# A change to a kernel

A Trainium2 kernel in raw Bass. Each change is traced through the code before it is run; then its result is given, and at the end why.

## The inputs

From the reference program:

~~~python
kernel_name = 'mk_conv_attn_hybrid_d4_conv_nhwc128_r2_65a61b'
~~~

The reference program's inputs, by name, type and shape:

~~~text
x: float32 [2, 32, 32, 64]
L0_conv_w_in: float32 [256, 64]
L0_conv_conv_w: float32 [128, 1, 3, 3]
L0_conv_conv_b: float32 [128]
L0_conv_x_proj_w: float32 [4, 40, 128]
L0_conv_dt_w: float32 [4, 128, 8]
L0_conv_dt_b: float32 [4, 128]
L0_conv_A_logs: float32 [512, 16]
L0_conv_Ds: float32 [512]
L0_conv_ln_w: float32 [128]
L0_conv_ln_b: float32 [128]
L0_conv_w_out: float32 [64, 128]
L1_conv_Wf: float32 [64, 64]
L1_conv_bf: float32 [64]
L1_conv_Wi: float32 [64, 64]
L1_conv_bi: float32 [64]
L1_conv_Wd: float32 [64, 64]
L1_conv_bd: float32 [64]
L1_conv_A_real: float32 [32, 7, 7]
L1_conv_A_imag: float32 [32, 7, 7]
L1_conv_B_real: float32 [32, 7, 7]
L1_conv_B_imag: float32 [32, 7, 7]
L2_attn_w_in: float32 [384, 64]
L2_attn_w_out: float32 [64, 128]
L2_attn_b_out: float32 [64]
L2_attn_ln_w: float32 [64]
L2_ffn_router_w: float32 [64, 8]
L2_ffn_router_b: float32 [8]
L2_ffn_expert_w: float32 [8, 64, 64]
L2_ffn_expert_b: float32 [8, 64]
L3_attn_v_matrix: float32 [4, 8, 1, 64, 64]
L3_attn_q_matrix: float32 [4, 8, 1, 64, 64]
L3_ffn_sigma: float32 [16]
L3_ffn_phi: float32 [2048, 16]
L3_ffn_M_u: float32 [4, 3, 64, 64]
L3_ffn_M_phi_plus: float32 [4, 16, 64, 64]
L3_ffn_M_phi_minus: float32 [4, 16, 64, 64]
L3_ffn_log_weights: float32 [4]
L3_ffn_gumbel: float32 [4]
~~~

## The kernel

This version passes the check below. Parts that the changes do not touch are left out, as marked.

~~~python
from contextlib import ExitStack
import numpy as np
import concourse.bass as bass
from concourse import mybir
F32 = mybir.dt.float32
F32R = mybir.dt.float32r
ALU = mybir.AluOpType
ACT = mybir.ActivationFunctionType
AX = mybir.AxisListType
ADD, SUB, MUL, MAX, MIN = ALU.add, ALU.subtract, ALU.mult, ALU.max, ALU.min
P = 128
B, H, W, C = 2, 32, 32, 64
L = H * W
HALF = L // 2
DI, NS, RANK = 128, 16, 8
DIRS = (1, 2, 3, 0)
ND = len(DIRS)
GROUPS = DI // (P // NS)
UNITS = ND * B * GROUPS
PER = B * GROUPS
C2 = C // 2
KK = 49
T2 = 16
HEADS, DH = 4, 32
QKV = 3 * HEADS * DH
TILES = 8
UN = TILES * B
E = 8
LAYERS, LH = 4, 8
KF = 16
TAPS = 3
TOE = 2 * HALF + 1
SPANS = ((0, 64), (64, 128), (128, 256), (256, 512))
LOG_RATE_MAX, STEP_MIN = 69.0, 1e-28
_o = 0
CONST = {}
# ... lines 37 to 40 left out
NCONST = _o
V_CONVB, V_D, V_LNW, V_LNB, V_BF, V_BI, V_BD, NVEC = 0, 1, 5, 6, 7, 9, 11, 13
R_BOUT, R_LNW, R_RB, R_LW, R_GU, NROW = 0, 64, 128, 136, 140, 144
STEPS = {
# ... lines 45 to 52 left out
def wait(engine, sem, value):
    if isinstance(value, int) and value <= 0:
        return
    engine.wait_ge(sem, value)
def program(nc, x_cm, consts, vec, rows, sel_c, w_in, conv_w, w_dt, w_bc, par, w_out, w_gate, ab, dft,
            w_qv, w_k, w_attn, w_router, w_expert, b_expert, v_t, q_t, phi, sigma, m_phi, m_u, out):
    with ExitStack() as ctx:
        def sb(name, shape, dtype=F32):
            return ctx.enter_context(nc.sbuf_tensor(name, shape, dtype))
        sems = {}
        def sig(name):
            if name not in sems:
                sems[name] = ctx.enter_context(nc.semaphore(name))
            return sems[name]
        steps_made = {engine: 0 for engine in STEPS}
        def step_of(name):
            return next((engine, names.index(name) + 1) for engine, names in STEPS.items() if name in names)
        def reach(name):
            engine, value = step_of(name)
            steps_made[engine] += 1
            assert steps_made[engine] == value, name
            return sig(engine + "_steps")
        def after(name):
            engine, value = step_of(name)
            return sig(engine + "_steps"), value
        ps = ctx.enter_context(nc.psum_tensor("ps", [P, 8, HALF], F32))
        def banks(a, n=2):
            return ps[:, a:a + n, :].rearrange("p a n -> p (a n)")
        cst = sb("cst", [P, NCONST])
        vecs = sb("vecs", [P, NVEC])
        rowb = sb("rowb", [P, NROW])
# ... lines 84 to 86 left out
        tok = sb("tok", [P, TILES, P])
        def con(name):
            return cst[:, CONST[name][0]:CONST[name][1]]
        ident = con("ident")
        sel = sb("sel", [P, 8, P], F32R)
# ... lines 92 to 95 left out
        AREA = 36 * L + KF
        area = sb("area", [P, AREA])
        cut = [0]
        def take(n):
            a = cut[0]
            cut[0] += n
            assert cut[0] <= AREA, cut
            return area[:, a:a + n]
# ... lines 104 to 106 left out
        decay = take(2 * L).rearrange("p (s n) -> p s n", s=2)
        drive = take(4 * L).rearrange("p (s n) -> p s n", s=4)
        state = take(8 * L).rearrange("p (s n) -> p s n", s=8)
        tz, ta, te, tw = take(L), take(L), take(L), take(L)
        ysum = (tz, ta)
        tu = tok[:].rearrange("p j n -> p (j n)")
        high = lambda t: t.bitcast(F32R)
        spec = take(2 * L).rearrange("p (r n) -> p r n", r=4)
        ai2, bi2 = (take(L).rearrange("p (r n) -> p r n", r=2) for _ in range(2))
        w_all = take(ND * 3 * P).rearrange("p (k a m) -> p k a m", k=ND, a=3)
        w_now = take(3 * P).rearrange("p (a m) -> p a m", a=3)
        x_norm = state[:, 0, :]
        response = drive[:, 0, :], drive[:, 1, :]
        sel_in = drive[:, 2, :]
        w_dt_sb = drive[0:RANK, 3, :].rearrange("p (a k m) -> p a k m", a=2, k=ND)
        w_front = state[:, 2:4, :].rearrange("p s n -> p (s n)")[:, 0:11 * DI]
        w_taps, w_in_sb = w_front[:, 0:9 * DI], w_front[:, 9 * DI:]
        convw_b = state[:, 4:6, :].rearrange("p s n -> p (s n)")[:, 0:9 * DI]
        ab_sb = state[0:2 * KK, 4:6, :].rearrange("p s n -> p (s n)")[:, 9 * DI:9 * DI + P].rearrange(
            "p (f m) -> p f m", f=2)
        dft_sb = state[:, 6:8, :]
        cut[0] = 0
        xn1, sp_f, sp_i, sp_r, sp_a, sp_x, sp_d, sp_o, sp_v, sp_m, sp_n, sp_s = (take(L) for _ in range(12))
        cut[0] = 0
        toep = take(KF * TOE).rearrange("p (k n) -> p k n", k=KF)
# ... lines 132 to 137 left out
        cut[0] = KF * TOE
# ... lines 139 to 141 left out
        cut[0] = tail
# ... lines 143 to 149 left out
        cut[0] = tail
# ... lines 151 to 155 left out
        cut[0] = KF * TOE + 4 * L
# ... lines 157 to 161 left out
        cut[0] = later
# ... lines 163 to 166 left out
        cut[0] = tail
# ... lines 168 to 175 left out
        small = sb("small", [P, 352])
# ... lines 177 to 183 left out
        phi_dram = nc.dram_tensor("phi_scaled", [2 * KF, 640], F32)
        def chainer(engine, sem):
            count = [0]
            def link(ins, hold=True):
                count[0] += 1
                ins.then_inc(sem, 1)
                if hold:
                    engine.wait_ge(sem, count[0])
            return link
        HEAD = 8
        def scan_loop(engine, slot):
            for s in range(HEAD):
                slot(0, s)
            with engine.Fori(0, ND - 1) as k:
                for s in range(HEAD, PER):
                    slot(k, s)
                for s in range(HEAD):
                    slot(k + 1, s)
            for s in range(HEAD, PER):
                slot(ND - 1, s)
        def split_slot(k, s):
            b, i = divmod(s, GROUPS)
            return B * k + b, b, i
        def following(k, b):
            return (k, 1) if b == 0 else (k + 1, 0)
        def ends(k, b):
            return isinstance(k, int) and k == ND - 1 and b == B - 1
        POOL_COLS = 160
        def recurrence(engine, link, cols):
            def pairs(t):
                return t.rearrange("p (r n) -> p r n", r=2)[:, :, cols]
            width = cols.stop - cols.start
            f, i, r, x, d, o, v, m, n = (pairs(t) for t in (sp_f, sp_i, sp_r, sp_x, sp_d, sp_o, sp_v, sp_m, sp_n))
            s, lg = pairs(sp_s), pairs(sp_a)
            def both(t):
                return t.unsqueeze(1).broadcast_to([P, 2, width])
            def tt(out, a, b, op, hold=True):
                link(engine.tensor_tensor(out, a, b, op), hold)
            engine.wait_ge(sig("gates_out"), 3)
            tt(m, both(spec[:, 2, cols]), x, MUL, False)
            tt(n, bi2[:, :, cols], x[:, ::-1, :], MUL, False)
            tt(v, r, lg, ADD)
            tt(m, m, n, ADD, False)
            engine.wait_ge(sig("gates_out"), 5)
            tt(v, v, i, MUL, False)
            tt(d, both(spec[:, 0, cols]), f, MUL, False)
            tt(o, ai2[:, :, cols], f, MUL)
            tt(v, v, m, MUL)
            for level in range(4):
                tt(m, d, v, MUL, False)
                tt(n, o, v[:, ::-1, :], MUL)
                tt(m, m, n, ADD)
                tt(v, v, m, ADD, level == 3)
                if level < 3:
                    tt(s[:, 0, :], d[:, 0, :], d[:, 1, :], ADD, False)
                    tt(s[:, 1, :], o[:, 0, :], o[:, 1, :], MUL, False)
                    tt(n, d, d, MUL)
                    tt(o, o, both(s[:, 0, :]), MUL, False)
                    tt(d, n, both(s[:, 1, :]), ADD)
        def units(t):
            return t.rearrange("p (u c) -> p u c", u=UN)
        def over(t, n):
            return t.unsqueeze(2).broadcast_to([P, t.shape[1], n])
# ... lines 247 to 249 left out
        def norm_dve(dve, link, n, src, dst):
            for u in range(UN):
                ins = dve.bn_stats(bn[:, u, :], units(src)[:, u, :])
            link(ins)
            dve.tensor_tensor(st_sum, bn[:, :, 1], bn[:, :, 4], ADD)
            link(dve.tensor_tensor(st_dif, bn[:, :, 1], bn[:, :, 4], SUB), False)
            link(dve.tensor_tensor(st_var, bn[:, :, 2], bn[:, :, 5], ADD))
            link(dve.tensor_tensor(st_dif, st_dif, st_dif, MUL))
            dve.scalar_tensor_tensor(st_var, st_dif, C / 4, st_var, MUL, ADD).then_inc(sig("norm_var"), 1)
            link(dve.scalar_tensor_tensor(units(ln_c), over(st_sum, C), -0.5, units(src), MUL, ADD))
            dve.wait_ge(sig("norm_rstd"), n)
            dve.tensor_tensor(units(dst), units(ln_c), over(st_rstd, C), MUL).then_inc(sig("normed"), 1)
        def norm_act(act, link, n):
            act.wait_ge(sig("norm_var"), n)
            link(act.activation(st_rstd, st_var, ACT.Ln, bias=eps5[:], scale=1.0 / C))
            act.activation(st_rstd, st_rstd, ACT.Exp, scale=-0.5).then_inc(sig("norm_rstd"), 1)
        def filtered(engine, k, a, s):
            wait(engine, sig("convolved"), 2 * k + s + 1)
            if s == 0 and (not isinstance(k, int) or k >= 2):
                engine.wait_ge(sig("mixed"), k - 1)
            b = 0 if engine is nc.scalar else 1
            dst, src = filt[64 * s:64 * s + 64, a, b, :], banks(2 + 2 * s)[64 * b:64 * b + 64]
            if b == 0:
                engine.activation(dst, src, ACT.Copy).then_inc(sig("filtered_0"), 1)
            else:
                engine.tensor_copy(dst, src).then_inc(sig("filtered_1"), 1)
        def filter_loop(engine, split_rows):
            def pair_of(k0, more):
                for a in range(2):
                    for s in range(2):
                        filtered(engine, k0 + a, a, s)
                    if more:
                        split_rows(k0 + 2 + a, a)
            pair_of(0, True)
            with engine.Fori(1, KF // 2 - 1) as pair:
                pair_of(2 * pair, True)
            pair_of(KF - 2, False)
        def copy_g(engine, l, copy, src):
            b = 0 if engine is nc.vector else 1
            engine.wait_ge(sig("g_done"), l + 1)
            own = slice(64 * b, 64 * b + 64)
            extra = () if b == 0 else (ACT.Copy,)
            for row in range(2):
                at = slice(64 * row, 64 * row + 64)
                copy(g_two[at, b, at], src[own, own], *extra)
            copy(g_sb[own, own], src[own, own], *extra).then_inc(sig(f"g_ready_{b}"), 1)
        block = ctx.enter_context(nc.Block())
        @block.sync
        def _(sp):
            def load(name, dst, src):
                sp.dma_start(dst, src).then_inc(sig(name), 16)
            load("x_in", x_res[:], x_cm)
            load("w_in_in", w_in_sb, w_in)
# ... lines 303 to 319 left out
            def restack(n, b):
                for what, (ready, parts) in enumerate((("delta_split", (ta, te)), ("u_split", (tu, tw)))):
                    wait(sp, sig(ready), n + 1)
                    if what == 0:
                        wait(sp, sig("steps_spread"), GROUPS * (n - 1))
                    for part, src in enumerate(parts):
                        for half in range(2):
                            sp.dma_start(stack[64 * part:64 * part + 64, b, what, half, :].bitcast(F32),
                                         src[64 * half:64 * half + 64]).then_inc(sig("stacked"), 16)
# ... lines 329 to 355 left out
        def _(pool):
# ... lines 357 to 359 left out
            pool.memset(eps8[:], 1e-8)
            pool.memset(eps5[:], 1e-5).then_inc(sig("eps_set"), 1)
            pool.wait_ge(sig("w_in_in"), 16)
            pool.wait_ge(sig("conv_w_in"), 16)
            pool.tensor_tensor(w_taps.rearrange("p (t d) -> p t d", t=9), w_in_sb[:, 0:DI].unsqueeze(1).broadcast_to([P, 9, DI]),
                               convw_b.rearrange("p (t d) -> p t d", t=9), MUL).then_inc(sig("taps_ready"), 1)
            pool.memset(sig_sb[:, 1:2], 0.25).then_inc(sig("quarter"), 1)
            pool.wait_ge(sig("quarter"), 1)
            pool.wait_ge(sig("sigma_in"), 16)
            pool.wait_ge(sig("phi_in"), 16)
            link(pool.tensor_tensor(sig_sb[:, 2:3], sig_sb[:, 0:1], sig_sb[:, 1:2], ALU.pow))
            pool.tensor_scalar(phi_sb, phi_sb, sig_sb[:, 2:3], None, MUL).then_inc(sig("phi_scaled"), 1)
            def rest(n):
                wait(pool, sig("w_rest"), n + 1)
                pool.tensor_tensor(te, te, tw, ADD).then_inc(sig("rest_ready"), 1)
            def low(n):
                wait(pool, sig("delta_high"), n + 1)
                pool.tensor_tensor(high(te), tz, ta, SUB).then_inc(sig("delta_split"), 1)
            def slot(k, s):
                n, b, i = split_slot(k, s)
                if i == 0:
                    wait(pool, sig("c_ready"), n + 1)
                wait(pool, sig("scanned"), GROUPS * n + i + 1)
                pool.tensor_tensor(state[:, i % 8, :], state[:, i % 8, :], c_rep[:, b, :],
                                   MUL).then_inc(sig("weighed"), 1)
                if i == 5 and not ends(k, b):
                    rest(n + 1)
                if i == 7 and not ends(k, b):
                    low(n + 1)
            rest(0)
            low(0)
            scan_loop(pool, slot)
            recurrence(pool, link, slice(HALF - POOL_COLS, HALF))
            pool.sem_inc(sig("pool_recurred"), 1)
            def of_span(g):
                return w_seg.rearrange("p k (g e) -> p k g e", g=4)[:, :, g, :]
            pool.wait_ge(*after("attn_done"))
            for i in range(4):
                plus, minus = (m_in[:, i % 2, s].rearrange("p (k e) -> p k e", k=KF) for s in range(2))
                pool.wait_ge(sig("m_weighted"), 2 * (i + 1))
                ins = pool.tensor_tensor(of_span(3 - i), plus, minus, ADD)
                if i:
                    link(ins)
                    ins = pool.tensor_tensor(of_span(3 - i), of_span(3 - i), of_span(4 - i), ADD)
# ... lines 404 to 415 left out
            def weights(k, a):
                if not isinstance(k, int) or k >= 2:
                    pool.wait_ge(sig("mixed"), k - 1)
                pool.tensor_copy(w_work[:, a:a + 1, :], w_seg[:, bass.ds(k, 1), :]).then_inc(sig("w_work_set"), 1)
# ... lines 420 to 426 left out
        def _(act):
# ... lines 428 to 431 left out
            link(act.activation(small[:, 4:5], small[:, 3:4], ACT.Ln, bias=eps5[:]))
            act.activation(small[:, 5:6], small[:, 4:5], ACT.Exp, scale=-0.5).then_inc(sig("gn_rstd"), 1)
            act.wait_ge(sig("gn_out"), 1)
            for b in range(B):
                own = slice(64 * b, 64 * b + 64)
                act.activation(pads[b][own, 1:33, 1:33], x_norm[own].rearrange("p (h w) -> p h w", h=H),
                               ACT.Copy).then_inc(sig("x_high"), 1)
            act.wait_ge(sig("taps_ready"), 1)
            act.activation(front_hl[:, 0, :], w_front, ACT.Copy).then_inc(sig("front_high"), 1)
            act.wait_ge(sig("w_dt_done"), 1)
            act.activation(w_all[:, :, 0, :], ps[:, 6, :].rearrange("p (a m) -> p a m", a=ND),
                           ACT.Copy).then_inc(sig("w_dt_ready"), 1)
            act.wait_ge(sig("par_min"), 1)
            act.activation(par_sb[:, :, 0:16], par_sb[:, :, 0:16], ACT.Exp).then_inc(sig("par_exp"), 1)
            def set_weights(k):
                act.activation(w_now.unsqueeze(1), w_all[:, bass.ds(k, 1), :, :],
                               ACT.Copy).then_inc(sig("w_now_set"), 1)
                act.activation(bias_now[:].unsqueeze(1), par_sb[:, bass.ds(k, 1), 16:17],
                               ACT.Copy).then_inc(sig("bias_set"), 1)
            def set_rates(k):
                wait(act, sig("decayed"), PER * k)
                act.activation(par_now[:].unsqueeze(1), par_sb[:, bass.ds(k, 1), 0:16],
                               ACT.Copy).then_inc(sig("rates_set"), 1)
            def soft(n, k, b, step):
                if step == "z":
                    wait(act, sig("projected"), 3 * n + 1)
                    wait(act, sig("stacked"), 128 * n)
                    wait(act, sig("bias_set"), k + 1)
                    act.activation(tz, banks(6), ACT.Identity, bias=bias_now[:]).then_inc(sig("tz_ready"), 1)
                    act.activation(ta, banks(6), ACT.Abs, bias=bias_now[:]).then_inc(sig("abs_ready"), 1)
                elif step == "exp":
                    wait(act, sig("abs_ready"), n + 1)
                    act.activation(te, ta, ACT.Exp, scale=-1.0).then_inc(sig("exp_ready"), 1)
                elif step == "one_plus":
                    wait(act, sig("exp_ready"), n + 1)
                    act.activation(tw, te, ACT.Identity, bias=1.0).then_inc(sig("w_ready"), 1)
                elif step == "log":
                    wait(act, sig("w_ready"), n + 1)
                    act.activation(ta, tw, ACT.Ln).then_inc(sig("log_ready"), 1)
                elif step == "rest":
                    wait(act, sig("log_ready"), n + 1)
                    act.activation(tw, tw, ACT.Identity, bias=1.0, scale=-1.0).then_inc(sig("w_rest"), 1)
                elif step == "b":
                    wait(act, sig("projected"), 3 * n + 2)
                    act.activation(b_rep[:, b, :], banks(6), ACT.Copy).then_inc(sig("b_ready"), 1)
                elif step == "delta":
                    wait(act, sig("delta_ready"), n + 1)
                    act.activation(high(ta), tz, ACT.Copy).then_inc(sig("delta_high"), 1)
                elif step == "u":
                    wait(act, sig("u_ready"), n + 1)
                    act.activation(high(tu), tw, ACT.Copy).then_inc(sig("u_high"), 1)
                elif step == "c":
                    wait(act, sig("projected"), 3 * n + 3)
                    act.activation(c_rep[:, b, :], banks(6), ACT.Copy).then_inc(sig("c_ready"), 1)
            soft_at = {2: ["z"], 3: ["exp"], 4: ["one_plus"], 5: ["log"], 6: ["rest", "b"], 8: ["delta"],
                       9: ["u"], 10: ["c"]}
            def slot(k, s):
# ... lines 489 to 493 left out
                act.activation(decay[:, i % 2, :], banks(0), ACT.Exp,
                               scale=par_now[:, i:i + 1]).then_inc(sig("decayed"), 1)
                nk, nb = following(k, b)
                for step in soft_at.get(i, []) if not ends(k, b) else []:
                    soft(n + 1, nk, nb, step)
                if i == 4:
                    pk, pb = (k - 1, 1) if b == 0 else (k, 0)
                    if not isinstance(pk, int) or 0 <= pk < ND - 1:
                        wait(act, sig("summed"), 4 * n)
                        act.activation(xs[:, pb, bass.ds(pk, 1), :], banks(4).unsqueeze(1),
                                       ACT.Copy).then_inc(sig("y_free"), 1)
                if s == 12 and not (isinstance(k, int) and k == ND - 1):
                    set_weights(k + 1)
# ... lines 507 to 514 left out
            act.wait_ge(sig("vecs_in"), 16)
            def conv_out(b):
                act.wait_ge(sig("conv_done"), b + 1)
                act.activation(xs[:, b, 3, :], banks(0), ACT.Silu,
                               bias=vecs[:, V_CONVB:V_CONVB + 1]).then_inc(sig("xc_ready"), 1)
            def gate_out(b):
                act.wait_ge(sig("z_done"), b + 1)
                act.activation(z_gate[:, b, :], banks(6), ACT.Silu).then_inc(sig("z_ready"), 1)
            conv_out(0)
            gate_out(0)
            act.preload_act_table_set("natural_log_exp_and_others")
            for step in ("z", "exp", "one_plus", "log", "rest", "b"):
                soft(0, 0, 0, step)
            act.wait_ge(sig("spec_done"), 1)
            act.activation(spec[:, 0:2, :], ps[:, 2:4, :], ACT.Copy)
            act.activation(spec[:, 2:4, :], ps[:, 4:6, :], ACT.Copy, scale=0.1).then_inc(sig("spec_out"), 1)
            act.wait_ge(sig("spec_out"), 1)
            act.activation(response[0], spec[:, 0:2, :].rearrange("p r n -> p (r n)"),
                           ACT.Square).then_inc(sig("spec_sq"), 1)
            act.wait_ge(sig("phi_out"), 16)
            for step in ("delta", "u"):
                soft(0, 0, 0, step)
            act.wait_ge(sig("mag_sq"), 1)
            mag, scale, scale_b = response[0][:, 0:HALF], response[1][:, 0:HALF], response[1][:, HALF:L]
            link(act.activation(scale, mag, ACT.Ln, bias=eps8[:]))
            link(act.activation(mag, scale, ACT.Exp, scale=0.5))
            act.activation(scale_b, mag, ACT.Ln, bias=eps8[:])
            link(act.activation(scale, mag, ACT.Exp, scale=-1.0))
            act.activation(scale, scale, ACT.Ln, bias=1.0).then_inc(sig("scale_logs"), 1)
            soft(0, 0, 0, "c")
            act.wait_ge(sig("scale_sum"), 1)
            act.activation(scale, scale, ACT.Exp, scale=-1.0).then_inc(sig("scale_exp"), 1)
            act.wait_ge(sig("sel_in"), 16)
            act.activation(sel[:].rearrange("p v m -> p (v m)"), sel_in, ACT.Copy).then_inc(sig("sel_ready"), 1)
            act.wait_ge(*after("pick_logits"))
            act.activation(small[:, 40:44], small[:, 36:40], ACT.Exp, bias=small[:, 45:46]).then_inc(reach("pick_exp"), 1)
            for dst, r in ((bi2, 3), (ai2, 1)):
                if r == 1:
                    act.wait_ge(sig("spec_ready"), 1)
                act.activation(dst[:, 0, :], spec[:, r, :], ACT.Copy, scale=-1.0)
                act.activation(dst[:, 1, :], spec[:, r, :], ACT.Copy)
            act.preload_act_table_set("silu_and_others")
            conv_out(1)
            gate_out(1)
            act.preload_act_table_set("natural_log_exp_and_others")
            act.sem_inc(sig("y_free"), 1)
            scan_loop(act, slot)
            squares = (te, tw)
            for b in range(B):
                act.wait_ge(sig("y_centered"), b + 1)
                act.activation(squares[b], ysum[b], ACT.Square).then_inc(sig("y_squares"), 1)
            for b in range(B):
                act.wait_ge(sig("y_var"), b + 1)
                link(act.activation(squares[b], banks(4 + 2 * b), ACT.Ln, bias=eps5[:]))
                act.activation(squares[b], squares[b], ACT.Exp, scale=-0.5).then_inc(sig("y_rstd"), 1)
            for b in range(B):
                act.wait_ge(sig("y_normed"), b + 1)
                act.activation(ysum[b], ysum[b], ACT.Identity, bias=vecs[:, V_LNB:V_LNB + 1],
                               scale=vecs[:, V_LNW:V_LNW + 1]).then_inc(sig("y_affine"), 1)
            act.wait_ge(sig("gn_var"), 2)
            link(act.activation(small[:, 4:5], small[:, 3:4], ACT.Ln, bias=eps5[:]))
            act.activation(small[:, 5:6], small[:, 4:5], ACT.Exp, scale=-0.5).then_inc(sig("gn_rstd"), 1)
            def pairs(t):
                return t.rearrange("p (r n) -> p r n", r=2)
# ... lines 579 to 583 left out
            link(act.activation(sp_a, sp_a, ACT.Exp, scale=-1.0))
            act.activation(sp_a, sp_a, ACT.Ln, bias=1.0).then_inc(sig("gates_out"), 1)
            act.wait_ge(sig("gates_done"), 2)
            act.activation(sp_x, banks(6), ACT.Copy).then_inc(sig("gates_out"), 2)
# ... lines 588 to 594 left out
            act.preload_act_table_set("natural_log_exp_and_others")
            def to_tokens(n, dst, first=2):
                act.wait_ge(sig("turned"), n)
                act.activation(dst, banks(first), ACT.Copy).then_inc(sig("turned_out"), 1)
            to_tokens(1, tok_flat)
            norm_act(act, link, 1)
# ... lines 601 to 608 left out
            act.wait_ge(*after("q_shifted"))
            act.activation(q_e, q_e, ACT.Exp).then_inc(reach("q_exp"), 1)
            act.wait_ge(*after("k_turned"))
            act.activation(k_tok, ps[:, 4:8, :].rearrange("p a n -> p (a n)"), ACT.Copy).then_inc(reach("k_tok_ready"), 1)
# ... lines 613 to 617 left out
            act.wait_ge(*after("r_shifted"))
            act.activation(gates[:, 0:P], gates[:, 0:P], ACT.Exp).then_inc(reach("r_exp"), 1)
            for i in range(4):
                act.wait_ge(sig(f"m_in_{i % 2}"), 16 * (i // 2 + 1))
                act.wait_ge(*after("picked"))
                for s in range(2):
                    at = 56 + 4 * s + i
                    act.activation(m_in[:, i % 2, s], m_in[:, i % 2, s], ACT.Copy,
                                   scale=small[:, at:at + 1]).then_inc(sig("m_weighted"), 1)
            act.wait_ge(*after("g_turned"))
            act.activation(gates[:, 5 * P:6 * P], ps[:, 3, 0:P], ACT.Copy).then_inc(reach("g_t_ready"), 1)
# ... lines 629 to 632 left out
            for l in range(LAYERS):
# ... lines 634 to 637 left out
                if l == 0:
                    act.wait_ge(sig("ar_in"), 16)
                    for i in range(4):
                        act.activation(ar_in[:, i, :], ar_in[:, i, :], ACT.Copy,
                                       scale=small[:, 56 + i:57 + i]).then_inc(sig("ar_weighted"), 1)
                if l < LAYERS - 1:
                    copy_g(act, l + 1, act.activation, ps[:, 7, 0:P])
# ... lines 645 to 653 left out
            def toep_high(k, a):
                if not isinstance(k, int) or k >= 2:
                    act.wait_ge(sig("convolved"), 2 * k - 2)
                act.activation(toep_hl[:, a, 0:1, :], toep[:, bass.ds(k, 1), :], ACT.Copy).then_inc(sig("toep_high"), 1)
# ... lines 658 to 668 left out
        def _(dve):
            link = chainer(dve, sig("dve_step"))
            pair_ps = ps[:, 7, 0:2]
            def group_norm(x, n):
                for h in range(2):
                    link(dve.bn_stats(small[:, 8 + 6 * h:14 + 6 * h], x[:, h * HALF:(h + 1) * HALF]))
                dve.bn_aggr(small[:, 0:2], small[:, 8:20]).then_inc(sig("gn_stats"), 1)
                dve.wait_ge(sig("gn_pair"), n)
                link(dve.tensor_copy(small[:, 20:22], pair_ps))
                link(dve.tensor_tensor(small[:, 2:3], small[:, 0:1], small[:, 20:21], SUB))
                dve.scalar_tensor_tensor(small[:, 3:4], small[:, 2:3], small[:, 2:3], small[:, 21:22],
                                         MUL, ADD).then_inc(sig("gn_var"), 1)
                dve.wait_ge(sig("gn_rstd"), n)
            dve.wait_ge(sig("x_in"), 16)
            group_norm(x_res, 1)
            dve.tensor_scalar(x_norm, x_res[:], small[:, 20:21], small[:, 5:6], SUB, MUL).then_inc(sig("gn_out"), 1)
            for b in range(B):
                own, other = slice(64 * b, 64 * b + 64), slice(64 * (1 - b), 64 * (1 - b) + 64)
                dve.wait_ge(sig("x_high"), b + 1)
                dve.tensor_tensor(pads[b][other, 1:33, 1:33], x_norm[own].rearrange("p (h w) -> p h w", h=H),
                                  pads[b][own, 1:33, 1:33].bitcast(F32), SUB).then_inc(sig("x_low"), 1)
            dve.wait_ge(sig("front_high"), 1)
            dve.tensor_tensor(front_hl[:, 1, :], w_front, front_hl[:, 0, :].bitcast(F32), SUB).then_inc(sig("front_low"), 1)
            dve.wait_ge(sig("par_in"), 16)
            rates = par_sb[:, :, 0:16]
            dve.tensor_scalar(rates, rates, LOG_RATE_MAX, None, MIN).then_inc(sig("par_min"), 1)
            dve.wait_ge(sig("par_exp"), 1)
            dve.tensor_scalar(rates, rates, -1.0, None, MUL).then_inc(sig("par_neg"), 1)
            dve.wait_ge(sig("vecs_in"), 16)
            link(dve.tensor_reduce(small[:, 24:25], vecs[:, V_D:V_D + 4], AX.X, ADD))
            link(dve.tensor_scalar(small[:, 26:28], vecs[:, V_BF:V_BF + 2], 2.0, None, ADD))
            def finish_soft(n, k, b, step):
                if step == 0:
                    wait(dve, sig("tz_ready"), n + 1)
                    wait(dve, sig("log_ready"), n + 1)
                    dve.scalar_tensor_tensor(tz, tz, STEP_MIN, ta, MAX, ADD).then_inc(sig("soft_sum"), 1)
                elif step == 1:
                    wait(dve, sig("soft_sum"), n + 1)
                    wait(dve, sig("rest_ready"), n + 1)
                    dve.tensor_tensor(tz, tz, te, ADD).then_inc(sig("delta_ready"), 1)
                elif step == 2:
                    wait(dve, sig("delta_ready"), n + 1)
                    dve.tensor_tensor(tw.unsqueeze(1), tz.unsqueeze(1),
                                      xs[:, b, bass.ds(k, 1), :], MUL).then_inc(sig("u_ready"), 1)
                elif step == 3:
                    wait(dve, sig("u_high"), n + 1)
                    dve.tensor_tensor(high(tw), tw, tu, SUB).then_inc(sig("u_split"), 1)
            def drive_unit(n, b, i):
                if i == 0:
                    wait(dve, sig("b_ready"), n + 1)
                wait(dve, sig("drives_spread"), GROUPS * n + i + 1)
                wait(dve, sig("scanned"), GROUPS * n + i - 3)
                dve.tensor_tensor(drive[:, i % 4, :], banks(2), b_rep[:, b, :], MUL).then_inc(sig("driven"), 1)
            def slot(k, s):
                n, b, i = split_slot(k, s)
# ... lines 724 to 737 left out
            def outputs(b):
                dve.wait_ge(sig("summed"), 4 * (B * (ND - 1) + b + 1))
                dve.scalar_tensor_tensor(ysum[b], xs[:, b, 3, :], small[:, 24:25], banks(4),
                                         MUL, ADD).then_inc(sig("y_last"), 1)
            def scan_orders(b):
                dve.wait_ge(sig("xc_ready"), b + 1)
                nat = xs[:, b, 3, :]
                turned_grid = nat.rearrange("p (h w) -> p w h", h=H)
                dve.tensor_copy(xs[:, b, 0, :].rearrange("p (w h) -> p w h", w=W), turned_grid)
                dve.tensor_copy(xs[:, b, 1, :], nat[:, ::-1])
                dve.tensor_copy(xs[:, b, 2, :].rearrange("p (w h) -> p w h", w=W),
                                turned_grid[:, ::-1, ::-1]).then_inc(sig("orders_ready"), 1)
            scan_orders(0)
            dve.wait_ge(sig("orders_ready"), 1)
            for step in range(3):
                finish_soft(0, 0, 0, step)
            pair_sum = lambda t: dve.tensor_tensor(t[:, 0:HALF], t[:, 0:HALF], t[:, HALF:L], ADD)
            dve.wait_ge(sig("spec_sq"), 1)
            pair_sum(response[0]).then_inc(sig("mag_sq"), 1)
            finish_soft(0, 0, 0, 3)
            dve.wait_ge(sig("scale_logs"), 1)
            pair_sum(response[1]).then_inc(sig("scale_sum"), 1)
            logits, peak, probs, hard = small[:, 36:40], small[:, 44:45], small[:, 40:44], small[:, 48:52]
            rank = con("rank")
            dve.wait_ge(sig("rows_in"), 16)
            dve.wait_ge(sig("consts_in"), 16)
            link(dve.tensor_tensor(logits, rowb[:, R_LW:R_LW + 4], rowb[:, R_GU:R_GU + 4], ADD))
            link(dve.tensor_reduce(peak, logits, AX.X, MAX))
            dve.tensor_scalar(small[:, 45:46], peak, -1.0, None, MUL).then_inc(reach("pick_logits"), 1)
            dve.wait_ge(*after("pick_exp"))
            link(dve.tensor_reduce(peak, probs, AX.X, ADD))
            link(dve.reciprocal(peak, peak))
            link(dve.tensor_scalar(probs, probs, peak, None, MUL))
            link(dve.tensor_reduce(peak, probs, AX.X, MAX))
            link(dve.tensor_scalar(hard, probs, peak, None, ALU.is_equal))
            link(dve.tensor_tensor(hard, hard, rank[:, 4:8], MUL))
            link(dve.tensor_reduce(peak, hard, AX.X, MAX))
            link(dve.tensor_scalar(hard, hard, peak, None, ALU.is_equal))
            link(dve.tensor_tensor(hard, hard, probs, SUB))
            link(dve.tensor_tensor(small[:, 56:60], hard, probs, ADD))
            dve.tensor_scalar(small[:, 60:64], small[:, 56:60], con("sign"), None, MUL).then_inc(reach("picked"), 1)
            dve.wait_ge(sig("scale_exp"), 1)
            for r in range(2):
                ins = dve.scalar_tensor_tensor(spec[:, r, :], response[1][:, 0:HALF], 0.95, spec[:, r, :], MUL, MUL)
            ins.then_inc(sig("spec_ready"), 1)
            scan_orders(1)
            dve.wait_ge(sig("z_done"), 2)
            drive_unit(0, 0, 0)
            scan_loop(dve, slot)
            outputs(1)
            dve.wait_ge(sig("y_free"), B * (ND - 1) + 1)
            for b in range(B):
                y = ysum[b]
                grid = y.rearrange("p (h w) -> p h w", h=H)
                turned = xs[:, b, 0, :].rearrange("p (w h) -> p h w", w=W)
                turned_back = xs[:, b, 2, :].rearrange("p (w h) -> p h w", w=W)[:, ::-1, ::-1]
                link(dve.tensor_tensor(grid, grid, turned, ADD))
                link(dve.tensor_tensor(y, y, xs[:, b, 1, ::-1], ADD))
                dve.tensor_tensor(grid, grid, turned_back, ADD).then_inc(sig("y_ready"), 1)
            for b in range(B):
                dve.wait_ge(sig("y_mean"), b + 1)
                dve.tensor_tensor(ysum[b], ysum[b], banks(2 * b), SUB).then_inc(sig("y_centered"), 1)
            for b in range(B):
                dve.wait_ge(sig("y_rstd"), b + 1)
# ... lines 802 to 807 left out
            group_norm(x_res, 2)
            dve.tensor_scalar(xn1, x_res[:], small[:, 20:21], small[:, 5:6], SUB, MUL).then_inc(sig("gn_out"), 1)
            recurrence(dve, link, slice(0, HALF - POOL_COLS))
            dve.sem_inc(sig("dve_recurred"), 1)
# ... lines 812 to 818 left out
            link(dve.tensor_reduce(small[:, 128:129], ps[:, 4:8, :].rearrange("p a n -> p (a n)"), AX.X, MAX))
            dve.tensor_scalar(small[:, 129:130], small[:, 128:129], -1.0, None, MUL).then_inc(reach("k_max"), 1)
            q_heads = qv[:, :, 0:P].rearrange("p u (h d) -> p u h d", h=HEADS)
            q_st = small[:, 136:200]
# ... lines 823 to 825 left out
            link(dve.tensor_reduce(q_st.rearrange("p (u h) -> p u h", u=UN), q_heads, AX.X, MAX))
            dve.tensor_tensor(q_sh, q_heads, q_rep, SUB).then_inc(reach("q_shifted"), 1)
            dve.wait_ge(*after("q_exp"))
            link(dve.tensor_reduce(q_st, q_e.rearrange("p (g d) -> p g d", d=DH), AX.X, ADD))
# ... lines 830 to 834 left out
            dve.wait_ge(*after("ctx_done"))
            dve.tensor_tensor(ctx_m, ps[:, 4, 0:P], con("heads"), MUL).then_inc(reach("ctx_ready"), 1)
            dve.wait_ge(*after("mix_done"))
            dve.tensor_scalar(mix_m, ps[:, 5, 0:C], small[:, 131:132], None, MUL).then_inc(reach("mix_ready"), 1)
            def row(col, n=C):
                return rowb[:, col:col + n].unsqueeze(1).broadcast_to([P, UN, n])
# ... lines 841 to 853 left out
            link(dve.tensor_reduce(top, lg, AX.X, MAX))
            dve.tensor_tensor(lg, lg, over(top, E), SUB).then_inc(reach("r_shifted"), 1)
            dve.wait_ge(*after("r_exp"))
            def first_best(dst, src, best):
                link(dve.tensor_reduce(best, src, AX.X, MAX))
                link(dve.tensor_tensor(dst, src, over(best, E), ALU.is_equal))
                link(dve.tensor_tensor(dst, dst, ranks, MUL))
                link(dve.tensor_reduce(den, dst, AX.X, MAX))
                link(dve.tensor_tensor(dst, dst, over(den, E), ALU.is_equal))
# ... lines 863 to 871 left out
            for u in range(UN):
# ... lines 873 to 876 left out
                if u >= 1:
                    dve.wait_ge(sig("weighted"), u)
                    dve.tensor_reduce(units(xn)[:, u - 1, :], prod[:, (u - 1) % 2, :].rearrange(
                        "p (e c) -> p c e", e=E), AX.X, ADD).then_inc(sig("expert_sum"), 1)
                    dve.wait_ge(sig("expert_sum"), u)
            dve.wait_ge(sig("weighted"), UN)
# ... lines 883 to 912 left out
            def toep_low(k, a):
                dve.wait_ge(sig("toep_high"), k + 1)
                dve.tensor_tensor(toep_hl[:, a, 1:2, :], toep[:, bass.ds(k, 1), :],
                                  toep_hl[:, a, 0:1, :].bitcast(F32), SUB).then_inc(sig("toep_low"), 1)
# ... lines 917 to 925 left out
            def half(ap, h):
                return ap[:, h * HALF:(h + 1) * HALF]
            def pair_mean(n):
                pe.wait_ge(sig("gn_stats"), n)
                pe.matmul(ps[:, 7, 0:2], con("pair"), small[:, 0:2], start=True, stop=True).then_inc(sig("gn_pair"), 1)
# ... lines 931 to 937 left out
            def convolution(b, h):
                for t in range(9):
                    dy, dx = divmod(t, 3)
                    for part in range(2):
                        mm = pe.matmul(ps[:, h, :], front_hl[:, part, t * DI:(t + 1) * DI],
                                       pads[b][:, 16 * h + dy:16 * h + dy + 16, dx:dx + W],
                                       start=(t + part == 0), stop=(t + part == 9))
                if h == 1:
                    mm.then_inc(sig("conv_done"), 1)
            def gate(b):
                for h in range(2):
                    for part in range(2):
                        mm = pe.matmul(ps[:, 6 + h, :], front_hl[:, part, 10 * DI:11 * DI],
                                       pads[b][:, 16 * h + 1:16 * h + 17, 1:1 + W], start=(part == 0), stop=(part == 1))
                mm.then_inc(sig("z_done"), 1)
            def project(n, k, b, what, h):
                if h == 0:
                    if what == 0:
                        wait(pe, sig("w_now_set"), k + 1)
                        wait(pe, sig("c_ready"), n)
                    else:
                        wait(pe, sig(("abs_ready", "b_ready")[what - 1]), n + 1)
                mm = pe.matmul(ps[:, 6 + h, :].unsqueeze(1), w_now[:, what, :],
                               xs[:, b, bass.ds(k, 1), h * HALF:(h + 1) * HALF], start=True, stop=True)
                if h == 1:
                    mm.then_inc(sig("projected"), 1)
            def spread(n, b, i):
                u = GROUPS * n + i
                if i == 0:
                    wait(pe, sig("stacked"), 128 * (n + 1))
                j, v = i % 4, i // 4
                for what, used, spread_out in ((1, "driven", "drives_spread"), (0, "decayed", "steps_spread")):
                    wait(pe, sig(used), u)
                    for h in range(2):
                        mm = pe.matmul(ps[:, 2 * what + h, :], sel[:, 4 * (j % 2) + v, :],
                                       stack[:, b, what, j // 2, h * HALF:(h + 1) * HALF],
                                       start=True, stop=True)
                    mm.then_inc(sig(spread_out), 1)
            def sum_states(n, b, v, h, free=None):
                if h == 0:
                    wait(pe, sig("weighed"), GROUPS * n + 4 * v + 4)
                    if v == 0:
                        free()
                for j in range(4):
                    mm = pe.matmul(ps[32 * j:32 * j + 32, 4 + h, :], red[:, v, :],
                                   state[:, (4 * v + j) % 8, h * HALF:(h + 1) * HALF],
                                   start=(v == 0), stop=(v == 3))
                if h == 1:
                    mm.then_inc(sig("summed"), 1)
# ... lines 987 to 990 left out
                def free():
                    if ends(k, b):
                        pe.wait_ge(sig("y_last"), 1)
                    else:
                        wait(pe, sig("y_free"), n + 1)
# ... lines 996 to 1068 left out
            def turn(src, bank):
                for j in range(TILES):
                    mm = pe.transpose(ps[:, bank + j // 4, (j % 4) * P:(j % 4 + 1) * P], src(j), ident)
                mm.then_inc(sig("turned"), 1)
            def tile(t):
                return lambda j: t[:, j * P:(j + 1) * P]
# ... lines 1075 to 1236 left out
    def part(name):
        return c[:, CONST[name][0]:CONST[name][1]]
# ... lines 1239 to 1242 left out
    sel = np.stack([(p[:, None] % 64 - 8 * v) == p[None, :] // NS for v in range(8)], 1).astype(np.float32)
# ... lines 1244 to 1259 left out
def layouts(i):
    two = lambda a: np.concatenate([a, a], 0)
    d = list(DIRS)
    def blocks(a):
        out = np.zeros((B, C) + a.shape[1:-1] + (B, a.shape[-1]), np.float32)
        for b in range(B):
            out[b, ..., b, :] = a
        return out.reshape((P,) + a.shape[1:-1] + (B * a.shape[-1],))
    def heads(a):
        return a.reshape(LAYERS, 4, 2, C, C).transpose(2, 4, 0, 1, 3).reshape(P, LAYERS, 4, C)
    w_qkv = i["L2_attn_w_in"].T
    consts, sel, dft = constants()
# ... lines 1272 to 1276 left out
    for col, name in ((V_BF, "bf"), (V_BI, "bi"), (V_BD, "bd")):
        vec[:, col:col + 2] = np.tile(i["L1_conv_" + name].reshape(2, C2).T, (4, 1))
# ... lines 1279 to 1319 left out
_OUT = ((P, TILES * P), "float32")
def kernel(**inputs):
    import concourse.bacc as _bacc
    from concourse.bass_utils import run_bass_kernel_spmd as _run
    arrays = {f"in_{k}_dram": np.ascontiguousarray(v) for k, v in
              layouts({k: np.asarray(v) for k, v in inputs.items()}).items()}
    nc = _bacc.Bacc("TRN2", target_bir_lowering=False, num_devices=1)
    args = [nc.dram_tensor(k, a.shape, mybir.dt.from_np(a.dtype), kind="ExternalInput").ap()
            for k, a in arrays.items()]
    out = nc.dram_tensor("out_0_dram", _OUT[0], F32, kind="ExternalOutput").ap()
    program(nc, *args, out)
    got = _run(nc, [arrays], core_ids=[0]).results[0]["out_0_dram"]
    return got[::-1].reshape(P, 4, 2, B, C).transpose(3, 1, 0, 2, 4).reshape(B, H, W, C)
~~~

## The check

Each version is built for the chip and then run in the instruction-level simulator with its race detector on. The run must end, and the outputs must be finite and agree with the reference within bounds. A version can fail by a data race, a semaphore race, a deadlock, NaN or inf, wrong values, a read of memory that it has not written, or a refusal by the build. The simulator fills memory that was never written with NaN and refuses most reads of bytes that still belong to an earlier tile. The race detector takes semaphore waits and drains, with what follows from them, as order. Queue order serves between TensorE's matmuls and transposes, except in the row-tile case below; on another engine it does not order a compute instruction's write after an earlier compute instruction's read, whatever the distance. It also counts as data races, when nothing orders them, two engines on one PSUM bank and 32-partition quadrant, reads included; two matmuls from different row tiles of one tiling mode into one bank and quadrant; and two Pool instructions in which different Q7 cores both read or both write the same 16 partitions, the cores being counted from each operand's start partition. A wait on an engine's compute instruction covers its earlier compute instructions. Most reads of SBUF or PSUM bytes last written under another tensor's name are refused, padding included.

## Change 1, to the kernel above

~~~diff
--- before.py
+++ after.py
@@ -116,7 +116,7 @@
         w_all = take(ND * 3 * P).rearrange("p (k a m) -> p k a m", k=ND, a=3)
         w_now = take(3 * P).rearrange("p (a m) -> p a m", a=3)
         x_norm = state[:, 0, :]
-        response = drive[:, 0, :], drive[:, 1, :]
+        response = state[:, 6, :], state[:, 7, :]
         sel_in = drive[:, 2, :]
         w_dt_sb = drive[0:RANK, 3, :].rearrange("p (a k m) -> p a k m", a=2, k=ND)
         w_front = state[:, 2:4, :].rearrange("p s n -> p (s n)")[:, 0:11 * DI]
@@ -369,6 +369,8 @@
             pool.wait_ge(sig("phi_in"), 16)
             link(pool.tensor_tensor(sig_sb[:, 2:3], sig_sb[:, 0:1], sig_sb[:, 1:2], ALU.pow))
             pool.tensor_scalar(phi_sb, phi_sb, sig_sb[:, 2:3], None, MUL).then_inc(sig("phi_scaled"), 1)
+            pool.wait_ge(sig("sel_in"), 16)
+            pool.tensor_copy(sel[:].rearrange("p v m -> p (v m)"), sel_in).then_inc(sig("sel_ready"), 1)
             def rest(n):
                 wait(pool, sig("w_rest"), n + 1)
                 pool.tensor_tensor(te, te, tw, ADD).then_inc(sig("rest_ready"), 1)
@@ -388,6 +390,10 @@
                     low(n + 1)
             rest(0)
             low(0)
+            for dst, r, ready in ((bi2, 3, "spec_out"), (ai2, 1, "spec_ready")):
+                pool.wait_ge(sig(ready), 1)
+                pool.tensor_scalar(dst[:, 0, :], spec[:, r, :], -1.0, None, MUL)
+                pool.tensor_copy(dst[:, 1, :], spec[:, r, :]).then_inc(sig("signed"), 1)
             scan_loop(pool, slot)
             recurrence(pool, link, slice(HALF - POOL_COLS, HALF))
             pool.sem_inc(sig("pool_recurred"), 1)
@@ -443,6 +449,8 @@
                            ACT.Copy).then_inc(sig("w_dt_ready"), 1)
             act.wait_ge(sig("par_min"), 1)
             act.activation(par_sb[:, :, 0:16], par_sb[:, :, 0:16], ACT.Exp).then_inc(sig("par_exp"), 1)
+            act.wait_ge(*after("pick_logits"))
+            act.activation(small[:, 40:44], small[:, 36:40], ACT.Exp, bias=small[:, 45:46]).then_inc(reach("pick_exp"), 1)
             def set_weights(k):
                 act.activation(w_now.unsqueeze(1), w_all[:, bass.ds(k, 1), :, :],
                                ACT.Copy).then_inc(sig("w_now_set"), 1)
@@ -532,8 +540,13 @@
             act.activation(response[0], spec[:, 0:2, :].rearrange("p r n -> p (r n)"),
                            ACT.Square).then_inc(sig("spec_sq"), 1)
             act.wait_ge(sig("phi_out"), 16)
-            for step in ("delta", "u"):
+            for step in ("delta", "u", "c"):
                 soft(0, 0, 0, step)
+            act.preload_act_table_set("silu_and_others")
+            conv_out(1)
+            gate_out(1)
+            act.preload_act_table_set("natural_log_exp_and_others")
+            act.sem_inc(sig("y_free"), 1)
             act.wait_ge(sig("mag_sq"), 1)
             mag, scale, scale_b = response[0][:, 0:HALF], response[1][:, 0:HALF], response[1][:, HALF:L]
             link(act.activation(scale, mag, ACT.Ln, bias=eps8[:]))
@@ -541,23 +554,8 @@
             act.activation(scale_b, mag, ACT.Ln, bias=eps8[:])
             link(act.activation(scale, mag, ACT.Exp, scale=-1.0))
             act.activation(scale, scale, ACT.Ln, bias=1.0).then_inc(sig("scale_logs"), 1)
-            soft(0, 0, 0, "c")
             act.wait_ge(sig("scale_sum"), 1)
             act.activation(scale, scale, ACT.Exp, scale=-1.0).then_inc(sig("scale_exp"), 1)
-            act.wait_ge(sig("sel_in"), 16)
-            act.activation(sel[:].rearrange("p v m -> p (v m)"), sel_in, ACT.Copy).then_inc(sig("sel_ready"), 1)
-            act.wait_ge(*after("pick_logits"))
-            act.activation(small[:, 40:44], small[:, 36:40], ACT.Exp, bias=small[:, 45:46]).then_inc(reach("pick_exp"), 1)
-            for dst, r in ((bi2, 3), (ai2, 1)):
-                if r == 1:
-                    act.wait_ge(sig("spec_ready"), 1)
-                act.activation(dst[:, 0, :], spec[:, r, :], ACT.Copy, scale=-1.0)
-                act.activation(dst[:, 1, :], spec[:, r, :], ACT.Copy)
-            act.preload_act_table_set("silu_and_others")
-            conv_out(1)
-            gate_out(1)
-            act.preload_act_table_set("natural_log_exp_and_others")
-            act.sem_inc(sig("y_free"), 1)
             scan_loop(act, slot)
             squares = (te, tw)
             for b in range(B):
@@ -697,6 +695,25 @@
             dve.wait_ge(sig("vecs_in"), 16)
             link(dve.tensor_reduce(small[:, 24:25], vecs[:, V_D:V_D + 4], AX.X, ADD))
             link(dve.tensor_scalar(small[:, 26:28], vecs[:, V_BF:V_BF + 2], 2.0, None, ADD))
+            logits, peak, probs, hard = small[:, 36:40], small[:, 44:45], small[:, 40:44], small[:, 48:52]
+            rank = con("rank")
+            dve.wait_ge(sig("rows_in"), 16)
+            dve.wait_ge(sig("consts_in"), 16)
+            link(dve.tensor_tensor(logits, rowb[:, R_LW:R_LW + 4], rowb[:, R_GU:R_GU + 4], ADD))
+            link(dve.tensor_reduce(peak, logits, AX.X, MAX))
+            dve.tensor_scalar(small[:, 45:46], peak, -1.0, None, MUL).then_inc(reach("pick_logits"), 1)
+            dve.wait_ge(*after("pick_exp"))
+            link(dve.tensor_reduce(peak, probs, AX.X, ADD))
+            link(dve.reciprocal(peak, peak))
+            link(dve.tensor_scalar(probs, probs, peak, None, MUL))
+            link(dve.tensor_reduce(peak, probs, AX.X, MAX))
+            link(dve.tensor_scalar(hard, probs, peak, None, ALU.is_equal))
+            link(dve.tensor_tensor(hard, hard, rank[:, 4:8], MUL))
+            link(dve.tensor_reduce(peak, hard, AX.X, MAX))
+            link(dve.tensor_scalar(hard, hard, peak, None, ALU.is_equal))
+            link(dve.tensor_tensor(hard, hard, probs, SUB))
+            link(dve.tensor_tensor(small[:, 56:60], hard, probs, ADD))
+            dve.tensor_scalar(small[:, 60:64], small[:, 56:60], con("sign"), None, MUL).then_inc(reach("picked"), 1)
             def finish_soft(n, k, b, step):
                 if step == 0:
                     wait(dve, sig("tz_ready"), n + 1)
@@ -755,34 +772,15 @@
             dve.wait_ge(sig("spec_sq"), 1)
             pair_sum(response[0]).then_inc(sig("mag_sq"), 1)
             finish_soft(0, 0, 0, 3)
+            scan_orders(1)
+            dve.wait_ge(sig("z_done"), 2)
+            drive_unit(0, 0, 0)
             dve.wait_ge(sig("scale_logs"), 1)
             pair_sum(response[1]).then_inc(sig("scale_sum"), 1)
-            logits, peak, probs, hard = small[:, 36:40], small[:, 44:45], small[:, 40:44], small[:, 48:52]
-            rank = con("rank")
-            dve.wait_ge(sig("rows_in"), 16)
-            dve.wait_ge(sig("consts_in"), 16)
-            link(dve.tensor_tensor(logits, rowb[:, R_LW:R_LW + 4], rowb[:, R_GU:R_GU + 4], ADD))
-            link(dve.tensor_reduce(peak, logits, AX.X, MAX))
-            dve.tensor_scalar(small[:, 45:46], peak, -1.0, None, MUL).then_inc(reach("pick_logits"), 1)
-            dve.wait_ge(*after("pick_exp"))
-            link(dve.tensor_reduce(peak, probs, AX.X, ADD))
-            link(dve.reciprocal(peak, peak))
-            link(dve.tensor_scalar(probs, probs, peak, None, MUL))
-            link(dve.tensor_reduce(peak, probs, AX.X, MAX))
-            link(dve.tensor_scalar(hard, probs, peak, None, ALU.is_equal))
-            link(dve.tensor_tensor(hard, hard, rank[:, 4:8], MUL))
-            link(dve.tensor_reduce(peak, hard, AX.X, MAX))
-            link(dve.tensor_scalar(hard, hard, peak, None, ALU.is_equal))
-            link(dve.tensor_tensor(hard, hard, probs, SUB))
-            link(dve.tensor_tensor(small[:, 56:60], hard, probs, ADD))
-            dve.tensor_scalar(small[:, 60:64], small[:, 56:60], con("sign"), None, MUL).then_inc(reach("picked"), 1)
             dve.wait_ge(sig("scale_exp"), 1)
             for r in range(2):
                 ins = dve.scalar_tensor_tensor(spec[:, r, :], response[1][:, 0:HALF], 0.95, spec[:, r, :], MUL, MUL)
             ins.then_inc(sig("spec_ready"), 1)
-            scan_orders(1)
-            dve.wait_ge(sig("z_done"), 2)
-            drive_unit(0, 0, 0)
             scan_loop(dve, slot)
             outputs(1)
             dve.wait_ge(sig("y_free"), B * (ND - 1) + 1)
~~~

### Trace

1. Hunks, in order.
   - `response` moves from `drive[:, 0:2]` to `state[:, 6:8]`.
   - Pool gains a copy of `sel_in` to `sel`, incrementing `sel_ready`.
   - Pool gains the writes of `bi2`, `ai2` before `scan_loop`, with a new semaphore `signed`.
   - ACT: `pick_exp` moves up behind `par_exp`.
   - ACT: "c", `conv_out(1)`, `gate_out(1)` and the `y_free` increment move before the `mag_sq` wait.
   - ACT: the `sel` copy, the old `pick_exp` and the `bi2`/`ai2` writes are removed.
   - DVE: the pick chain moves up behind `small[:, 26:28]`.
   - DVE: `scan_orders(1)`, the `z_done` wait and `drive_unit(0, 0, 0)` move before `scale_logs`.

2. `response` now lies on `dft_sb = state[:, 6:8, :]`. Does the first write hit live DFT data? The write is the ACT Square, behind `wait_ge(sig("spec_done"), 1)` and `spec_out`. The four banks 2 to 5 hold 4 x 512 columns, which matches the 2L columns of `dft_sb`. The PE increment line is left out. The Trainium skill's TensorE page states that matmuls complete in program order, so an increment on the last spectral matmul covers the earlier ones. The other early tenants are `x_norm` (slot 0), `w_front` (2:4), and `convw_b` and `ab_sb` (4:6). None touches slots 6 and 7.

3. Does the scan overwrite `response` too early? DVE writes `state[:, 6]` and `state[:, 7]` at units 6 and 7 of n=0. ACT's last access is the Exp with `scale_exp`, which DVE awaits, and a wait covers ACT's earlier reads of `mag`. DVE's own last read is `response[1][:, 0:HALF]` in the `spec_ready` instructions. Queue order does not order a later DVE write after it. The slot body is left out, but `drive_unit(0, 0, 4)` contains `wait(dve, sig("scanned"), 1)`, met by scan 0. Scan 0 was issued after the `spec_ready` instructions, so that wait covers them. It must precede scan 4 and hence scans 6 and 7, since each scan consumes its own drive.

4. `drive[:, 0, :]` is now written by `drive_unit(0, 0, 0)` before `scale_logs`. Its old tenant has gone, `sel_in` is `drive[:, 2]` and `w_dt_sb` is `drive[0:8, 3]`. Nothing printed reads slot 0 at that time.

5. Pool copy to `sel`: operands are SBUF, F32 in and F32R out. Pool already writes F32R in `low`, and 0/1 values are exact. It waits `sel_in` at 16. The DMA issue line is left out. Pool has already given `phi_scaled` and `taps_ready`, so SP would be held only by something Pool does later, and a plain load of an unused slot has no such need. `drive_unit(0, 0, 2)` overwrites `sel_in` after `drives_spread` 3. The PE matmuls behind that read `sel`, so they follow Pool's copy by `sel_ready`; PE's wait on it is not printed.

6. `sel_ready` no longer implies ACT progress. Does PE lose the order it gave over banks 2 and 3, which ACT read for `spec`? `spread(0, 0, 0)` waits `stacked` 128: eight DMAs of 16. Four of them follow `u_split`, which follows `u_high`, which ACT issues after `spec_out`. Banks 2 to 5 are therefore evacuated. For banks 0 and 1, the reader `conv_out(1)` came after the old `sel_ready` as well, so that order never rested on it. The PE line is left out.

7. Pool writes `bi2` and `ai2`. Sources: `spec[:, 3]` comes from ACT with `spec_out`, and `spec[:, 1]` from DVE with `spec_ready`; both are awaited. The immediate form and copy use SBUF only. Could an earlier tenant such as `phi_sb` still be under DMA? Its place is left out. Pool has passed `low(0)`, which waits `delta_high` 1, and ACT issues that after `phi_out` 16, so the DMA is finished.

8. Nobody waits `signed`. Are the reads in `recurrence` ordered? DVE reads `bi2[:, :, cols]` after the scan. Pool's `weighed` increments come later than these writes, PE waits `weighed` in `sum_states`, and DVE waits `summed` in `outputs`. A wait on Pool's instruction covers its earlier ones, so DVE is closed. For Pool itself, `gates_out` 3 from ACT follows `y_centered`, itself after DVE's `outputs` and thus `summed` and `weighed`. The same-engine read after write is closed by that chain. The two Pool instructions per pair write disjoint halves.

9. Pick chain. DVE waits `par_exp`, then `vecs_in`, `rows_in` and `consts_in`, gives `pick_logits` and waits `pick_exp`. ACT gives `par_exp` first and then waits `pick_logits`, so there is no cycle. Both are the first `reach` calls printed on their engines, in unchanged order; the `STEPS` list is partly left out. Columns 36:52 and 56:64 of `small` do not meet 0:28. The load issue lines are left out; such loads depend on inputs only.

10. New start-up order, run for deadlock. ACT: "delta" needs DVE `delta_ready`, "u" needs `u_ready` (both from `finish_soft` steps 1 and 2), and "c" needs `projected` 3, for which PE needs `b_ready` 1, given earlier. `conv_out(1)` and `gate_out(1)` need only PE. ACT then waits `mag_sq`. DVE gives `mag_sq` after `spec_sq`, before `scan_orders(1)`. `scan_orders(1)` needs `xc_ready` 2, which ACT gives without needing DVE beyond `u_ready`. `drive_unit(0, 0, 0)` needs `b_ready` 1 and `drives_spread` 1. PE needs `stacked` 128 from Pool's `low(0)` and DVE step 3, both already passed, and `sel_ready` from early Pool. Then come `scale_logs`, `scale_sum`, `scale_exp` and `spec_ready`, each waiting on an earlier instruction. Pool waits `spec_ready` before its scan, and nothing in that chain needs `weighed`. No cycle.

11. `y_free` now rises before the scale work. `free()` at n=0 guards banks 4 and 5, which ACT read before `spec_out`. The skill's PSUM page warns that a sequencer increment is not a completion signal. PE has also waited `weighed` 4, which follows Pool's `spec_out` wait, so the bank reads are covered anyway. The count is still one extra at the start.

12. ACT tables: Silu is preloaded for `conv_out(1)`, then the ln/exp set precedes Ln and Exp of the scale section. The values of `mag` and `scale` are unchanged; `finish_soft` does not touch them.

13. No fault follows from the printed lines. The riskiest new access is the scan's write over `response[1]` in `state[:, 7]`, closed by `wait(dve, sig("scanned"), GROUPS * n + i - 3)`. Next is the unwaited `signed`, closed through `weighed` and `summed`. The remaining risk lies in left-out PE and SP lines that might have leaned on ACT's old `sel_ready`. The forecast is a pass.

Verdict before the run: it passes the check (chance of passing: 84 in 100).

### Result

The version passed the check.

## Why change 1 passed

A near version deadlocked:

~~~text
DeadlockException: Deadlock detected!
simulate(): machine quiescent with 21 timeline(s) still parked — deadlock:
  core 0 I-1367: parked on SemWait { wait: SyncWait { sync_type: semaphore, id: 197, ant_name: Some("scalar_steps"), wait_mode: sem_ge_imm, wait_value: Some(1), wait_reg: None }, receive_overhead_ns: 7 }
  core 0 I-209: parked on SemWait { wait: SyncWait { sync_type: semaphore, id: 149, ant_name: Some("spec_ready"), wait_mode: sem_ge_imm, wait_value: Some(1), wait_reg: None }, receive_overhead_ns: 35 }
[cut]
~~~

From that version to this one:

~~~diff
--- before.py
+++ after.py
@@ -450,4 +450,6 @@
             act.wait_ge(sig("par_min"), 1)
             act.activation(par_sb[:, :, 0:16], par_sb[:, :, 0:16], ACT.Exp).then_inc(sig("par_exp"), 1)
+            act.wait_ge(*after("pick_logits"))
+            act.activation(small[:, 40:44], small[:, 36:40], ACT.Exp, bias=small[:, 45:46]).then_inc(reach("pick_exp"), 1)
             def set_weights(k):
                 act.activation(w_now.unsqueeze(1), w_all[:, bass.ds(k, 1), :, :],
@@ -555,6 +557,4 @@
             act.wait_ge(sig("scale_sum"), 1)
             act.activation(scale, scale, ACT.Exp, scale=-1.0).then_inc(sig("scale_exp"), 1)
-            act.wait_ge(*after("pick_logits"))
-            act.activation(small[:, 40:44], small[:, 36:40], ACT.Exp, bias=small[:, 45:46]).then_inc(reach("pick_exp"), 1)
             scan_loop(act, slot)
             squares = (te, tw)
@@ -696,4 +696,23 @@
             link(dve.tensor_reduce(small[:, 24:25], vecs[:, V_D:V_D + 4], AX.X, ADD))
             link(dve.tensor_scalar(small[:, 26:28], vecs[:, V_BF:V_BF + 2], 2.0, None, ADD))
+            logits, peak, probs, hard = small[:, 36:40], small[:, 44:45], small[:, 40:44], small[:, 48:52]
+            rank = con("rank")
+            dve.wait_ge(sig("rows_in"), 16)
+            dve.wait_ge(sig("consts_in"), 16)
+            link(dve.tensor_tensor(logits, rowb[:, R_LW:R_LW + 4], rowb[:, R_GU:R_GU + 4], ADD))
+            link(dve.tensor_reduce(peak, logits, AX.X, MAX))
+            dve.tensor_scalar(small[:, 45:46], peak, -1.0, None, MUL).then_inc(reach("pick_logits"), 1)
+            dve.wait_ge(*after("pick_exp"))
+            link(dve.tensor_reduce(peak, probs, AX.X, ADD))
+            link(dve.reciprocal(peak, peak))
+            link(dve.tensor_scalar(probs, probs, peak, None, MUL))
+            link(dve.tensor_reduce(peak, probs, AX.X, MAX))
+            link(dve.tensor_scalar(hard, probs, peak, None, ALU.is_equal))
+            link(dve.tensor_tensor(hard, hard, rank[:, 4:8], MUL))
+            link(dve.tensor_reduce(peak, hard, AX.X, MAX))
+            link(dve.tensor_scalar(hard, hard, peak, None, ALU.is_equal))
+            link(dve.tensor_tensor(hard, hard, probs, SUB))
+            link(dve.tensor_tensor(small[:, 56:60], hard, probs, ADD))
+            dve.tensor_scalar(small[:, 60:64], small[:, 56:60], con("sign"), None, MUL).then_inc(reach("picked"), 1)
             def finish_soft(n, k, b, step):
                 if step == 0:
@@ -754,23 +773,4 @@
             pair_sum(response[0]).then_inc(sig("mag_sq"), 1)
             finish_soft(0, 0, 0, 3)
-            logits, peak, probs, hard = small[:, 36:40], small[:, 44:45], small[:, 40:44], small[:, 48:52]
-            rank = con("rank")
-            dve.wait_ge(sig("rows_in"), 16)
-            dve.wait_ge(sig("consts_in"), 16)
-            link(dve.tensor_tensor(logits, rowb[:, R_LW:R_LW + 4], rowb[:, R_GU:R_GU + 4], ADD))
-            link(dve.tensor_reduce(peak, logits, AX.X, MAX))
-            dve.tensor_scalar(small[:, 45:46], peak, -1.0, None, MUL).then_inc(reach("pick_logits"), 1)
-            dve.wait_ge(*after("pick_exp"))
-            link(dve.tensor_reduce(peak, probs, AX.X, ADD))
-            link(dve.reciprocal(peak, peak))
-            link(dve.tensor_scalar(probs, probs, peak, None, MUL))
-            link(dve.tensor_reduce(peak, probs, AX.X, MAX))
-            link(dve.tensor_scalar(hard, probs, peak, None, ALU.is_equal))
-            link(dve.tensor_tensor(hard, hard, rank[:, 4:8], MUL))
-            link(dve.tensor_reduce(peak, hard, AX.X, MAX))
-            link(dve.tensor_scalar(hard, hard, peak, None, ALU.is_equal))
-            link(dve.tensor_tensor(hard, hard, probs, SUB))
-            link(dve.tensor_tensor(small[:, 56:60], hard, probs, ADD))
-            dve.tensor_scalar(small[:, 60:64], small[:, 56:60], con("sign"), None, MUL).then_inc(reach("picked"), 1)
             scan_orders(1)
             dve.wait_ge(sig("z_done"), 2)
~~~

The riskiest place is the pick handshake. DVE gives `pick_logits` and stops at `dve.wait_ge(*after("pick_exp"))`, so ACT's Exp must not sit behind anything that DVE gives later. Here ACT runs `act.wait_ge(*after("pick_logits"))` right after `par_exp`, and DVE's chain follows its own `par_exp` wait and `link(dve.tensor_scalar(small[:, 26:28], ...))`. Neither side needs a later signal of the other.

In the near version ACT's Exp stood after `act.wait_ge(sig("scale_sum"), 1)`, while DVE's chain stood before `pair_sum(response[1]).then_inc(sig("scale_sum"), 1)`. DVE waits `pick_exp`, and ACT waits `scale_sum`. The message shows I-1367 parked on `scalar_steps` at 1, which is `pick_exp`. I-209, parked on `spec_ready` at 1, is likely Pool's wait before the `ai2` writes, a follower of the cycle. ACT's own park on `scale_sum` is likely in the cut part.

Both moves are needed. With only DVE's chain early, a cycle stays: DVE would wait `pick_exp` before `scan_orders(0)`, PE would wait `orders_ready`, and ACT would stop at its wait on `projected`, before `scale_sum` (not run). With only ACT's Exp early, ACT would hold back the soft steps that DVE needs before its late chain (not run). The rule comes from the code: each engine's stream runs its waits in order, so two crossed waits never end.

On a chip. No chip run of this version is shown, and a pass in the simulator leaves that open.

The trace in hindsight. The forecast was right. Step 9 decided it: it ran the moved pick handshake and found `par_exp`, `pick_logits`, `pick_exp` without a cycle. Step 10 did the same for `mag_sq`, `scale_logs`, `scale_sum`, `scale_exp` and `spec_ready`.

Recounted: `stacked` 128 is eight DMAs of 16, `drive_unit(0, 0, 4)` waits `scanned` 1, `drive_unit(0, 0, 2)` waits `drives_spread` 3, and the first `sum_states` waits `weighed` 4.

Steps 2, 3, 5, 6, 7 and 9 rested partly on left-out lines: the spectral increment, the slot body, load issue, PE's `sel_ready` wait, the place of `phi_sb`, and `STEPS`. The pass settles those doubts for the checker.

To carry over. When one half of a two-engine handshake moves across other handshakes of the same two engines, list the waits and increments of both streams in order, and check that neither half stands behind a signal that the other engine gives only after its own wait.
